# A change to a kernel

A Trainium2 kernel in Tile for eight cores. Each change is traced through the code before it is run; then its result is given, and at the end why.

## The inputs

From the reference program:

~~~python
kernel_name = 'mk_perceiver_d1_seqx_r4_b7184f'
~~~

The reference program's inputs, by name, type and shape, before any split over the cores:

~~~text
x: bfloat16 [1, 256, 256]
ctx_768: bfloat16 [1, 4096, 192]
L0_xattn_Wq: bfloat16 [256, 1024]
L0_xattn_Wk: bfloat16 [192, 1024]
L0_xattn_Wv: bfloat16 [192, 1024]
L0_xattn_Wo: bfloat16 [1024, 256]
L0_xattn_bo: bfloat16 [256]
L0_attn_w_attn: bfloat16 [256, 288]
L0_attn_w_proj: bfloat16 [256, 256]
L0_ffn_router_w: bfloat16 [256, 8]
L0_ffn_router_b: bfloat16 [8]
L0_ffn_routed_w1: bfloat16 [8, 256, 128]
L0_ffn_routed_w3: bfloat16 [8, 256, 128]
L0_ffn_routed_w2: bfloat16 [8, 128, 256]
L0_ffn_shared_w1: bfloat16 [2, 256, 128]
L0_ffn_shared_w3: bfloat16 [2, 256, 128]
L0_ffn_shared_w2: bfloat16 [2, 128, 256]
~~~

## The kernel

This version passes the check below.

~~~python
import concourse.bass as bass
from concourse import mybir
BF = mybir.dt.bfloat16
F32 = mybir.dt.float32
ACTF = mybir.ActivationFunctionType
ALU = mybir.AluOpType
AX = mybir.AxisListType
NCORES = 8
T = 256
TOK = T // NCORES
EPS = 1e-5
NEG = -30000.0
def input_shard_spec():
    heads = (None, ("core_a", "core_b", "hbm"))
    return {"L0_xattn_Wq": heads, "L0_xattn_Wk": heads, "L0_xattn_Wv": heads}
def kernel(tc, ins, outs):
    nc = tc.nc
    x, ctx, out = ins["x"], ins["ctx_768"], outs[0]
    Wq, Wk, Wv = ins["L0_xattn_Wq"], ins["L0_xattn_Wk"], ins["L0_xattn_Wv"]
    Wo, bo = ins["L0_xattn_Wo"], ins["L0_xattn_bo"]
    Wa, Wp = ins["L0_attn_w_attn"], ins["L0_attn_w_proj"]
    RW, RB = ins["L0_ffn_router_w"], ins["L0_ffn_router_b"]
    groups = [list(range(NCORES))]
    with tc.sbuf_pool(name="const", bufs=1) as cp:
        def sb(shape, dt, name):
            return cp.tile(shape, dt, name=name)
        nc.scalar.preload_act_table_set("natural_log_exp_and_others")
        xT = sb([128, 2, 256], BF, "xT")
        nc.sync.dma_start_transpose(xT[:], x[0])
        ctxT = sb([128, 3, 2048], BF, "ctxT")
        cs = ctx[0].rearrange("(n two) c -> n (two c)", two=2)
        for i in range(4):
            nc.sync.dma_start_transpose(ctxT[:, :, i * 512:(i + 1) * 512], cs[i * 512:(i + 1) * 512, :])
        wq = sb([128, 2, 128], BF, "wq")
        nc.scalar.dma_start(out=wq[:], in_=Wq.rearrange("(c p) n -> p c n", p=128))
        wk02 = sb([128, 2, 128], BF, "wk02")
        wv02 = sb([128, 2, 128], BF, "wv02")
        wk1 = sb([128, 2, 128], BF, "wk1")
        wv1 = sb([128, 2, 128], BF, "wv1")
        nc.gpsimd.memset(wk1[:], 0.0)
        nc.gpsimd.memset(wv1[:], 0.0)
        for w, w02, w1 in ((Wk, wk02, wk1), (Wv, wv02, wv1)):
            nc.scalar.dma_start(out=w1[0:64, 0, :], in_=w[128:192, :])
            nc.scalar.dma_start(out=w1[64:128, 1, :], in_=w[0:64, :])
            nc.scalar.dma_start(out=w02[:, 0, :], in_=w[0:128, :])
            nc.scalar.dma_start(out=w02[:, 1, :], in_=w[64:192, :])
        wo = sb([128, 8, 256], BF, "wo")
        nc.gpsimd.dma_start(out=wo[:], in_=Wo.rearrange("(r p) n -> p r n", p=128))
        wa = sb([128, 2, 288], BF, "wa")
        nc.gpsimd.dma_start(out=wa[:], in_=Wa.rearrange("(c p) n -> p c n", p=128))
        bob = sb([128, 2], BF, "bob")
        with nc.allow_non_contiguous_dma(reason="256 bias values"):
            nc.gpsimd.dma_start(out=bob[:], in_=bo.rearrange("(m p) -> p m", p=128))
        wp = sb([64, 4, 256], BF, "wp")
        for g in range(4):
            nc.gpsimd.dma_start(
                out=wp[g * 16:(g + 1) * 16, :, :],
                in_=Wp[g * 64:(g + 1) * 64, :].rearrange("(h d) n -> d h n", d=16))
        rwb = sb([128, 2, 8], BF, "rwb")
        nc.gpsimd.dma_start(out=rwb[:], in_=RW.rearrange("(c p) e -> p c e", p=128))
        rbb = sb([TOK, 8], BF, "rbb")
        nc.gpsimd.dma_start(out=rbb[:], in_=RB.rearrange("(o e) -> o e", o=1).to_broadcast([TOK, 8]))
        w1 = sb([128, 2, 10, 128], BF, "w1")
        w3 = sb([128, 2, 10, 128], BF, "w3")
        w2 = sb([128, 10, 256], BF, "w2")
        for c in range(2):
            for wt, rn, sn in ((w1, "L0_ffn_routed_w1", "L0_ffn_shared_w1"), (w3, "L0_ffn_routed_w3", "L0_ffn_shared_w3")):
                nc.sync.dma_start(out=wt[:, c, 0:8, :], in_=ins[rn][:, c * 128:(c + 1) * 128, :].rearrange("e p h -> p e h"))
                nc.sync.dma_start(out=wt[:, c, 8:10, :], in_=ins[sn][:, c * 128:(c + 1) * 128, :].rearrange("e p h -> p e h"))
        nc.sync.dma_start(out=w2[:, 0:8, :], in_=ins["L0_ffn_routed_w2"].rearrange("e p n -> p e n"))
        nc.sync.dma_start(out=w2[:, 8:10, :], in_=ins["L0_ffn_shared_w2"].rearrange("e p n -> p e n"))
        ones = sb([128, 128], BF, "ones")
        nc.vector.memset(ones[:], 1.0 / 256)
        half = sb([TOK, 128], BF, "half")
        nc.vector.memset(half[:], 0.5)
        epsc = sb([128, 1], F32, "epsc")
        nc.vector.memset(epsc[:], EPS)
        ident = sb([128, 128], BF, "ident")
        nc.gpsimd.memset(ident[:], 0.0)
        nc.gpsimd.affine_select(out=ident[:], in_=ident[:], pattern=[[-1, 128]], base=0, channel_multiplier=1,
                                compare_op=ALU.not_equal, fill=1.0)
        qblk = sb([128, 512], BF, "qblk")
        nc.vector.memset(qblk[:], 0.0)
        vaug = sb([128, 32, 2, 65], BF, "vaug")
        nc.gpsimd.memset(vaug[:], 1.0)
        maskf = sb([128, 2, 256], BF, "maskf")
        nc.gpsimd.memset(maskf[:], 0.0)
        nc.gpsimd.affine_select(out=maskf[:], in_=maskf[:], pattern=[[-128, 2], [1, 256]], base=0, channel_multiplier=-1,
                                compare_op=ALU.is_ge, fill=NEG)
        hm = sb([128, 8, TOK], BF, "hm")
        nc.gpsimd.memset(hm[:], 1.0)
        nc.gpsimd.affine_select(out=hm[:], in_=hm[:], pattern=[[-16, 8], [0, TOK]], base=0, channel_multiplier=1,
                                compare_op=ALU.is_ge, fill=0.0)
        nc.gpsimd.affine_select(out=hm[:], in_=hm[:], pattern=[[16, 8], [0, TOK]], base=15, channel_multiplier=-1,
                                compare_op=ALU.is_ge, fill=0.0)
        v2aug = sb([128, 2, 17], BF, "v2aug")
        nc.vector.memset(v2aug[:], 1.0)
        pid = nc.vector.partition_id()
        masko = sb([128, 2, TOK], BF, "masko")
        nc.vector.tensor_copy(masko[:], maskf[:, :, bass.ds(pid * TOK, TOK)])
        bof = sb([128, 2], F32, "bof")
        nc.vector.tensor_copy(bof[:], bob[:])
        xb = sb([128, 2, TOK], F32, "xb")
        for m in range(2):
            nc.vector.tensor_scalar(out=xb[:, m, :], in0=xT[:, m, bass.ds(pid * TOK, TOK)], scalar1=bof[:, m:m + 1],
                                    scalar2=None, op0=ALU.add)
        wkr = sb([128, 2, 2, 8, 16], BF, "wkr")
        for b in range(2):
            nc.gpsimd.tensor_copy(wkr[:, :, b], wa[:, :, 256 + 16 * b:272 + 16 * b].unsqueeze(2).to_broadcast([128, 2, 8, 16]))
        rwf = sb([128, 2, 8], F32, "rwf")
        nc.vector.tensor_copy(rwf[:], rwb[:])
        rbf = sb([TOK, 8], F32, "rbf")
        nc.vector.tensor_copy(rbf[:], rbb[:])
        kT = sb([128, 2, 2048], BF, "kT")
        oT = sb([128, 256], BF, "oT")
        oall = sb([128, 8, TOK], BF, "oall")
        kv = sb([128, 2, TOK], BF, "kv")
        kvall = sb([128, 2, 8, TOK], BF, "kvall")
        ob = sb([TOK, 256], BF, "ob")
        oball = sb([TOK, 8, 256], BF, "oball")
        with tc.collective(replica_groups=groups, shared_outs=[oall[:], kvall[:], oball[:]], sems=3) as cc:
            with tc.psum_pool(name="pa", bufs=1) as pa, tc.sbuf_pool(name="wrk", bufs=3) as wk:
                stat = pa.tile([128, 512], F32, name="stat", tag="misc")
                for c in range(2):
                    nc.tensor.matmul(stat[:, 0:256], ones[:], xT[:, c, :], start=(c == 0), stop=(c == 1))
                xc = sb([128, 2, 256], BF, "xc")
                for c in range(2):
                    nc.vector.tensor_tensor(out=xc[:, c, :], in0=xT[:, c, :], in1=stat[:, 0:256], op=ALU.subtract)
                xsq = sb([128, 2, 256], BF, "xsq")
                nc.vector.tensor_tensor(out=xsq[:], in0=xc[:], in1=xc[:], op=ALU.mult)
                for c in range(2):
                    nc.tensor.matmul(stat[:, 256:512], ones[:], xsq[:, c, :], start=(c == 0), stop=(c == 1))
                rstd = sb([128, 256], F32, "rstd")
                nc.scalar.activation(rstd[:], stat[:, 256:512], ACTF.Ln, bias=epsc[:])
                nc.scalar.activation(rstd[:], rstd[:], ACTF.Exp, scale=-0.5)
                qp = pa.tile([128, 256], F32, name="qp", tag="misc")
                for c in range(2):
                    nc.tensor.matmul(qp[:], wq[:, c, :], xc[:, c, :], start=(c == 0), stop=(c == 1))
                for h in range(2):
                    r = slice(64 * h, 64 * h + 64)
                    nc.vector.tensor_tensor(out=qblk[r, 256 * h:256 * h + 256], in0=qp[r, :], in1=rstd[r, :], op=ALU.mult)
                av = pa.tile([128, 4, 65], F32, name="av", tag="av")
                first = True
                for i in range(4):
                    n = slice(i * 512, (i + 1) * 512)
                    for eo in range(2):
                        kp = pa.tile([128, 512], F32, name="kp", tag="kvp", bufs=2)
                        nc.tensor.matmul(kp[:], wk02[:, eo, :], ctxT[:, 2 * eo, n], start=True, stop=False)
                        nc.tensor.matmul(kp[:], wk1[:, eo, :], ctxT[:, 1, n], start=False, stop=True)
                        nc.vector.tensor_copy(kT[:, eo, n], kp[:])
                    for jj in range(2):
                        vp = pa.tile([128, 2, 2, 128], F32, name="vp", tag="kvp", bufs=2)
                        for j2 in range(2):
                            j = i * 4 + jj * 2 + j2
                            pn = slice(j * 128, (j + 1) * 128)
                            nc.tensor.matmul(vp[:, j2], ctxT[:, 1, pn], wv1[:], start=(j2 == 0), stop=False, skip_group_check=True)
                            nc.tensor.matmul(vp[:, j2, 0], ctxT[:, 0, pn], wv02[:, 0, :], start=False, stop=False, skip_group_check=True)
                            nc.tensor.matmul(vp[:, j2, 1], ctxT[:, 2, pn], wv02[:, 1, :], start=False, stop=(j2 == 1), skip_group_check=True)
                        t0 = (i * 4 + jj * 2) * 2
                        nc.vector.tensor_copy(vaug[:, t0:t0 + 4, :, 0:64],
                                              vp[:].rearrange("p a b (h d) -> p (a b) h d", h=2))
                    for jj in range(4):
                        j = i * 4 + jj
                        pn = slice(j * 128, (j + 1) * 128)
                        sc = pa.tile([128, 2, 512], F32, name="sc", tag="sc", bufs=2)
                        for eo in range(2):
                            nc.tensor.matmul(sc[:, eo], kT[:, eo, pn], qblk[:], start=True, stop=True)
                        P = wk.tile([128, 2, 2, 256], BF, name="P")
                        nc.scalar.activation(P[:].rearrange("p a h q -> p a (h q)"), sc[:], ACTF.Exp, scale=0.125)
                        for eo in range(2):
                            for qt in range(2):
                                for h in range(2):
                                    last = j == 15 and eo == 1 and qt == 1 and h == 1
                                    nc.tensor.matmul(av[:, qt * 2 + h], P[:, eo, h, qt * 128:(qt + 1) * 128],
                                                     vaug[:, 2 * j + eo, h, :], start=first, stop=last, skip_group_check=True)
                                    first = False
                rl = sb([128, 4], F32, "rl")
                nc.vector.reciprocal(rl[:], av[:, :, 64])
                on = sb([128, 4, 64], BF, "on")
                nc.vector.tensor_tensor(out=on[:], in0=av[:, :, 0:64], in1=rl[:].unsqueeze(2).to_broadcast([128, 4, 64]), op=ALU.mult)
                otp = pa.tile([128, 256], BF, name="otp", tag="misc")
                for qt in range(2):
                    nc.tensor.transpose(otp[:, qt * 128:(qt + 1) * 128], on[:, 2 * qt:2 * qt + 2, :].rearrange("p a d -> p (a d)"), ident[:])
                nc.vector.tensor_copy(oT[:], otp[:])
            cc.remote_dma_broadcast_einops(oall[:], oT[:].rearrange("p (s c) -> p s c", s=8), remote_sem=cc.sems[0],
                                           rearrange="R p S c -> S p R c")
            cc.wait_inc(cc.sems[0], 16, acquire=[oall[:]])
            with tc.psum_pool(name="pb", bufs=1) as pb:
                x1p = pb.tile([128, 2, TOK], F32, name="x1p", tag="a")
                for m in range(2):
                    for r in range(8):
                        nc.tensor.matmul(x1p[:, m, :], wo[:, r, m * 128:(m + 1) * 128], oall[:, r, :], start=(r == 0), stop=(r == 7))
                x1T = sb([128, 2, TOK], F32, "x1T")
                x1b = sb([128, 2, TOK], BF, "x1b")
                nc.vector.tensor_tensor(out=x1b[:], in0=x1p[:], in1=xb[:], op=ALU.add)
                nc.vector.tensor_tensor(out=x1T[:], in0=x1p[:], in1=xb[:], op=ALU.add)
                def layernorm(src, srcb, tag):
                    st = pb.tile([128, 2, TOK], F32, name="st" + tag, tag="st")
                    for c in range(2):
                        nc.tensor.matmul(st[:, 0], ones[:], srcb[:, c, :], start=(c == 0), stop=(c == 1))
                    c_ = sb([128, 2, TOK], F32, "c" + tag)
                    nc.vector.tensor_tensor(out=c_[:], in0=src[:], in1=st[:, 0:1].to_broadcast([128, 2, TOK]), op=ALU.subtract)
                    sq = sb([128, 2, TOK], BF, "sq" + tag)
                    nc.vector.tensor_tensor(out=sq[:], in0=c_[:], in1=c_[:], op=ALU.mult)
                    st2 = pb.tile([128, TOK], F32, name="sv" + tag, tag="st")
                    for c in range(2):
                        nc.tensor.matmul(st2[:], ones[:], sq[:, c, :], start=(c == 0), stop=(c == 1))
                    rs = sb([128, TOK], F32, "rs" + tag)
                    nc.scalar.activation(rs[:], st2[:], ACTF.Ln, bias=epsc[:])
                    nc.scalar.activation(rs[:], rs[:], ACTF.Exp, scale=-0.5)
                    return c_, rs
                c1, rs1 = layernorm(x1T, x1b, "1")
                xn1 = sb([128, 2, TOK], BF, "xn1")
                nc.vector.tensor_tensor(out=xn1[:], in0=c1[:], in1=rs1[:].unsqueeze(1).to_broadcast([128, 2, TOK]), op=ALU.mult)
                kvp = pb.tile([128, 2, TOK], F32, name="kvp2", tag="b")
                for b in range(2):
                    for c in range(2):
                        nc.tensor.matmul(kvp[:, b], wkr[:, c, b].rearrange("p r d -> p (r d)"), xn1[:, c, :], start=(c == 0), stop=(c == 1))
                nc.vector.tensor_copy(kv[:], kvp[:])
                cc.remote_dma_broadcast_einops(kvall[:], kv[:], remote_sem=cc.sems[1], repeat="R p b c -> S p b R c")
                qp2 = pb.tile([128, 2, TOK], F32, name="qp2", tag="a")
                for m in range(2):
                    for c in range(2):
                        nc.tensor.matmul(qp2[:, m], wa[:, c, m * 128:(m + 1) * 128], xn1[:, c, :], start=(c == 0), stop=(c == 1))
                qb2 = sb([128, 2, 8, TOK], BF, "qb2")
                for m in range(2):
                    nc.vector.tensor_tensor(out=qb2[:, m], in0=hm[:], in1=qp2[:, m:m + 1, :].to_broadcast([128, 8, TOK]), op=ALU.mult)
                s2 = pb.tile([128, 2, 512], F32, name="s2", tag="s2")
                for kc in range(2):
                    nc.tensor.matmul(s2[:, kc], ident[:], masko[:, kc:kc + 1, :].to_broadcast([128, 16, TOK]), start=True, stop=False, skip_group_check=True)
                cc.wait_inc(cc.sems[1], 16, acquire=[kvall[:]])
                P2 = sb([128, 2, 512], BF, "P2")
                for kc in range(2):
                    for m in range(2):
                        nc.tensor.matmul(s2[:, kc, m * 256:(m + 1) * 256], kvall[:, 0, kc * 4:(kc + 1) * 4, :].rearrange("p r c -> p (r c)"),
                                         qb2[:, m].rearrange("p h q -> p (h q)"), start=False, stop=(m == 1), skip_group_check=True)
                    nc.scalar.activation(P2[:, kc], s2[:, kc], ACTF.Exp, scale=0.25)
                vtp = pb.tile([128, 2, 16], BF, name="vtp", tag="b")
                for kc in range(2):
                    nc.tensor.transpose(vtp[:, kc], kvall[0:16, 1, kc * 4:(kc + 1) * 4, :].rearrange("p r c -> p (r c)"), ident[0:16, 0:16])
                nc.vector.tensor_copy(v2aug[:, :, 0:16], vtp[:])
                av2 = pb.tile([128, 4, 17], F32, name="av2", tag="a")
                for kc in range(2):
                    for g in range(4):
                        nc.tensor.matmul(av2[:, g], P2[:, kc, g * 128:(g + 1) * 128], v2aug[:, kc, :], start=(kc == 0 and g == 0),
                                         stop=(kc == 1 and g == 3), skip_group_check=True)
                rl2 = sb([128, 4], F32, "rl2")
                nc.vector.reciprocal(rl2[:], av2[:, :, 16])
                yn = sb([128, 4, 16], BF, "yn")
                nc.vector.tensor_tensor(out=yn[:], in0=av2[:, :, 0:16], in1=rl2[:].unsqueeze(2).to_broadcast([128, 4, 16]), op=ALU.mult)
                ytp = pb.tile([64, 128], BF, name="ytp", tag="b")
                nc.tensor.transpose(ytp[:], yn[:].rearrange("p g d -> p (g d)"), ident[:])
                yT = sb([64, 4, TOK], BF, "yT")
                nc.vector.tensor_copy(yT[:].rearrange("p h q -> p (h q)"), ytp[:])
                x2p = pb.tile([128, 2, TOK], F32, name="x2p", tag="a")
                for m in range(2):
                    for h in range(4):
                        nc.tensor.matmul(x2p[:, m], wp[:, h, m * 128:(m + 1) * 128], yT[:, h, :], start=(h == 0), stop=(h == 3))
                x2T = sb([128, 2, TOK], F32, "x2T")
                x2b = sb([128, 2, TOK], BF, "x2b")
                nc.vector.tensor_tensor(out=x2b[:], in0=x2p[:], in1=x1T[:], op=ALU.add)
                nc.vector.tensor_tensor(out=x2T[:], in0=x2p[:], in1=x1T[:], op=ALU.add)
                c2, rs2 = layernorm(x2T, x2b, "2")
                xn2 = sb([128, 2, TOK], BF, "xn2")
                nc.vector.tensor_tensor(out=xn2[:], in0=c2[:], in1=rs2[:].unsqueeze(1).to_broadcast([128, 2, TOK]), op=ALU.mult)
                xn2f = sb([128, 2, TOK], F32, "xn2f")
                nc.vector.tensor_tensor(out=xn2f[:], in0=c2[:], in1=rs2[:].unsqueeze(1).to_broadcast([128, 2, TOK]), op=ALU.mult)
                lgp = pb.tile([TOK, 8], F32, name="lgp", tag="b")
                for c in range(2):
                    nc.tensor.matmul(lgp[:], xn2f[:, c, :], rwf[:, c, :], start=(c == 0), stop=(c == 1))
                h1 = pb.tile([128, 10, TOK], F32, name="h1", tag="h1")
                h3 = pb.tile([128, 10, TOK], F32, name="h3", tag="h3")
                for wt, hp in ((w1, h1), (w3, h3)):
                    for e in range(10):
                        for c in range(2):
                            nc.tensor.matmul(hp[:, e], wt[:, c, e, :], xn2[:, c, :], start=(c == 0), stop=(c == 1))
                lg = sb([TOK, 8], F32, "lg")
                nc.vector.tensor_tensor(out=lg[:], in0=lgp[:], in1=rbf[:], op=ALU.add)
                mx = sb([TOK, 8], F32, "mx")
                nc.vector.max(out=mx[:], in_=lg[:])
                mid = sb([TOK, 1], F32, "mid")
                nc.vector.tensor_scalar(out=mid[:], in0=mx[:, 0:1], scalar1=mx[:, 1:2], scalar2=-0.5, op0=ALU.add, op1=ALU.mult)
                th = sb([TOK, 8], F32, "th")
                nc.scalar.activation(th[:], lg[:], ACTF.Tanh, bias=mid[:])
                msk = sb([TOK, 8], F32, "msk")
                nc.vector.tensor_scalar(out=msk[:], in0=lg[:], scalar1=mx[:, 1:2], scalar2=None, op0=ALU.is_ge)
                gt = sb([TOK, 8], F32, "gt")
                nc.vector.scalar_tensor_tensor(out=gt[:], in0=th[:], scalar=1.0, in1=msk[:], op0=ALU.add, op1=ALU.mult)
                gd = sb([TOK, 8, TOK], BF, "gd")
                nc.vector.tensor_tensor(out=gd[:], in0=gt[:].unsqueeze(2).to_broadcast([TOK, 8, TOK]),
                                        in1=ident[0:TOK, 0:TOK].unsqueeze(1).to_broadcast([TOK, 8, TOK]), op=ALU.mult)
                gp = pb.tile([128, 8, TOK], F32, name="gp", tag="st")
                nc.tensor.matmul(gp[:], half[:], gd[:], start=True, stop=True)
                s1 = sb([128, 10, TOK], F32, "s1")
                nc.scalar.activation(s1[:], h1[:], ACTF.Silu)
                hh = sb([128, 10, TOK], BF, "hh")
                hx = sb([128, 8, TOK], F32, "hx")
                nc.vector.tensor_tensor(out=hh[:, 8:10], in0=s1[:, 8:10], in1=h3[:, 8:10], op=ALU.mult)
                nc.vector.tensor_tensor(out=hx[:], in0=s1[:, 0:8], in1=h3[:, 0:8], op=ALU.mult)
                nc.vector.tensor_tensor(out=hh[:, 0:8], in0=hx[:], in1=gp[:], op=ALU.mult)
                op = pb.tile([TOK, 256], F32, name="op", tag="a")
                for c in range(2):
                    nc.tensor.matmul(op[:, c * 128:(c + 1) * 128], x2b[:, c, :], ident[:], start=(c == 0), stop=False, skip_group_check=True)
                for k, e in enumerate((8, 9, 0, 1, 2, 3, 4, 5, 6, 7)):
                    nc.tensor.matmul(op[:], hh[:, e, :], w2[:, e, :], start=False, stop=(k == 9), skip_group_check=True)
                nc.vector.tensor_copy(ob[:], op[:])
                cc.remote_dma_broadcast_einops(oball[:], ob[:], remote_sem=cc.sems[2], repeat="R p c -> S p R c")
                cc.wait_inc(cc.sems[2], 16, acquire=[oball[:]])
        nc.sync.dma_start(out=out[0].rearrange("(r p) c -> p r c", p=TOK), in_=oball[:])
~~~

## The check

Each version is built for the chip and then run in the instruction-level simulator with its race detector on. The run must end, and the outputs must be finite and agree with the reference within bounds. A version can fail by a data race, a semaphore race, a deadlock, NaN or inf, wrong values, a read of memory that it has not written, or a refusal by the build. The simulator fills memory that was never written with NaN and refuses most reads of bytes that still belong to an earlier tile. Tile gives a tile its slot at its first write; tiles of one tag take their slots in the order in which the code first writes them, while other ready work may be reordered; a deadlock over slots is found when the kernel is built. The race detector takes semaphore waits and drains, with what follows from them, as order. Queue order serves between TensorE's matmuls and transposes, except in the row-tile case below; on another engine it does not order a compute instruction's write after an earlier compute instruction's read, whatever the distance. It also counts as data races, when nothing orders them, two engines on one PSUM bank and 32-partition quadrant, reads included; two matmuls from different row tiles of one tiling mode into one bank and quadrant; and two Pool instructions in which different Q7 cores both read or both write the same 16 partitions, the cores being counted from each operand's start partition. A wait on an engine's compute instruction covers its earlier compute instructions. Most reads of SBUF or PSUM bytes last written under another tensor's name are refused, padding included.

## Change 1, to the kernel above

~~~diff
--- before.py
+++ after.py
@@ -29,21 +29,47 @@
         nc.sync.dma_start_transpose(xT[:], x[0])
         ctxT = sb([128, 3, 2048], BF, "ctxT")
         cs = ctx[0].rearrange("(n two) c -> n (two c)", two=2)
-        for i in range(4):
-            nc.sync.dma_start_transpose(ctxT[:, :, i * 512:(i + 1) * 512], cs[i * 512:(i + 1) * 512, :])
+        for lo, hi in ((0, 256), (256, 512), (512, 1024), (1024, 1536), (1536, 2048)):
+            nc.sync.dma_start_transpose(ctxT[:, :, lo:hi], cs[lo:hi, :])
+        def rows02(w):
+            a = w[:, :]
+            return bass.AP(tensor=a.tensor, offset=a.offset, ap=[[128, 128], [64 * 128, 2], [1, 128]])
         wq = sb([128, 2, 128], BF, "wq")
         nc.scalar.dma_start(out=wq[:], in_=Wq.rearrange("(c p) n -> p c n", p=128))
         wk02 = sb([128, 2, 128], BF, "wk02")
         wv02 = sb([128, 2, 128], BF, "wv02")
-        wk1 = sb([128, 2, 128], BF, "wk1")
-        wv1 = sb([128, 2, 128], BF, "wv1")
-        nc.gpsimd.memset(wk1[:], 0.0)
-        nc.gpsimd.memset(wv1[:], 0.0)
-        for w, w02, w1 in ((Wk, wk02, wk1), (Wv, wv02, wv1)):
-            nc.scalar.dma_start(out=w1[0:64, 0, :], in_=w[128:192, :])
-            nc.scalar.dma_start(out=w1[64:128, 1, :], in_=w[0:64, :])
-            nc.scalar.dma_start(out=w02[:, 0, :], in_=w[0:128, :])
-            nc.scalar.dma_start(out=w02[:, 1, :], in_=w[64:192, :])
+        wk1 = sb([128, 128], BF, "wk1")
+        wv1 = sb([128, 128], BF, "wv1")
+        for w, w02, w1_, eng in ((Wk, wk02, wk1, nc.scalar), (Wv, wv02, wv1, nc.gpsimd)):
+            eng.dma_start(out=w1_[0:64, :], in_=w[128:192, :])
+            eng.dma_start(out=w1_[64:128, :], in_=w[0:64, :])
+            eng.dma_start(out=w02[:], in_=rows02(w))
+        ones = sb([128, 128], BF, "ones")
+        nc.vector.memset(ones[:], 1.0 / 256)
+        half = sb([TOK, 128], BF, "half")
+        nc.vector.memset(half[:], 0.5)
+        epsc = sb([128, 1], F32, "epsc")
+        nc.vector.memset(epsc[:], EPS)
+        ident = sb([128, 128], BF, "ident")
+        nc.gpsimd.memset(ident[:], 0.0)
+        nc.gpsimd.affine_select(out=ident[:], in_=ident[:], pattern=[[-1, 128]], base=0, channel_multiplier=1,
+                                compare_op=ALU.not_equal, fill=1.0)
+        vaug = sb([128, 32, 2, 65], BF, "vaug")
+        nc.vector.memset(vaug[:, :, :, 64:65], 1.0)
+        zz = sb([128, 512], BF, "zz")
+        nc.vector.memset(zz[:], 0.0)
+        maskf = sb([128, 2, 256], BF, "maskf")
+        nc.gpsimd.memset(maskf[:], 0.0)
+        nc.gpsimd.affine_select(out=maskf[:], in_=maskf[:], pattern=[[-128, 2], [1, 256]], base=0, channel_multiplier=-1,
+                                compare_op=ALU.is_ge, fill=NEG)
+        hm = sb([128, 8, TOK], BF, "hm")
+        nc.gpsimd.memset(hm[:], 1.0)
+        nc.gpsimd.affine_select(out=hm[:], in_=hm[:], pattern=[[-16, 8], [0, TOK]], base=0, channel_multiplier=1,
+                                compare_op=ALU.is_ge, fill=0.0)
+        nc.gpsimd.affine_select(out=hm[:], in_=hm[:], pattern=[[16, 8], [0, TOK]], base=15, channel_multiplier=-1,
+                                compare_op=ALU.is_ge, fill=0.0)
+        v2aug = sb([128, 2, 17], BF, "v2aug")
+        nc.vector.memset(v2aug[:], 1.0)
         wo = sb([128, 8, 256], BF, "wo")
         nc.gpsimd.dma_start(out=wo[:], in_=Wo.rearrange("(r p) n -> p r n", p=128))
         wa = sb([128, 2, 288], BF, "wa")
@@ -69,32 +95,6 @@
                 nc.sync.dma_start(out=wt[:, c, 8:10, :], in_=ins[sn][:, c * 128:(c + 1) * 128, :].rearrange("e p h -> p e h"))
         nc.sync.dma_start(out=w2[:, 0:8, :], in_=ins["L0_ffn_routed_w2"].rearrange("e p n -> p e n"))
         nc.sync.dma_start(out=w2[:, 8:10, :], in_=ins["L0_ffn_shared_w2"].rearrange("e p n -> p e n"))
-        ones = sb([128, 128], BF, "ones")
-        nc.vector.memset(ones[:], 1.0 / 256)
-        half = sb([TOK, 128], BF, "half")
-        nc.vector.memset(half[:], 0.5)
-        epsc = sb([128, 1], F32, "epsc")
-        nc.vector.memset(epsc[:], EPS)
-        ident = sb([128, 128], BF, "ident")
-        nc.gpsimd.memset(ident[:], 0.0)
-        nc.gpsimd.affine_select(out=ident[:], in_=ident[:], pattern=[[-1, 128]], base=0, channel_multiplier=1,
-                                compare_op=ALU.not_equal, fill=1.0)
-        qblk = sb([128, 512], BF, "qblk")
-        nc.vector.memset(qblk[:], 0.0)
-        vaug = sb([128, 32, 2, 65], BF, "vaug")
-        nc.gpsimd.memset(vaug[:], 1.0)
-        maskf = sb([128, 2, 256], BF, "maskf")
-        nc.gpsimd.memset(maskf[:], 0.0)
-        nc.gpsimd.affine_select(out=maskf[:], in_=maskf[:], pattern=[[-128, 2], [1, 256]], base=0, channel_multiplier=-1,
-                                compare_op=ALU.is_ge, fill=NEG)
-        hm = sb([128, 8, TOK], BF, "hm")
-        nc.gpsimd.memset(hm[:], 1.0)
-        nc.gpsimd.affine_select(out=hm[:], in_=hm[:], pattern=[[-16, 8], [0, TOK]], base=0, channel_multiplier=1,
-                                compare_op=ALU.is_ge, fill=0.0)
-        nc.gpsimd.affine_select(out=hm[:], in_=hm[:], pattern=[[16, 8], [0, TOK]], base=15, channel_multiplier=-1,
-                                compare_op=ALU.is_ge, fill=0.0)
-        v2aug = sb([128, 2, 17], BF, "v2aug")
-        nc.vector.memset(v2aug[:], 1.0)
         pid = nc.vector.partition_id()
         masko = sb([128, 2, TOK], BF, "masko")
         nc.vector.tensor_copy(masko[:], maskf[:, :, bass.ds(pid * TOK, TOK)])
@@ -119,8 +119,13 @@
         ob = sb([TOK, 256], BF, "ob")
         oball = sb([TOK, 8, 256], BF, "oball")
         with tc.collective(replica_groups=groups, shared_outs=[oall[:], kvall[:], oball[:]], sems=3) as cc:
-            with tc.psum_pool(name="pa", bufs=1) as pa, tc.sbuf_pool(name="wrk", bufs=3) as wk:
-                stat = pa.tile([128, 512], F32, name="stat", tag="misc")
+            with tc.psum_pool(name="pa", bufs=1) as pa, tc.sbuf_pool(name="wrk", bufs=4) as wk, \
+                    tc.manual_schedule(engines={mybir.EngineType.PE}):
+                stq = pa.tile([128, 2, 512], F32, name="stq", tag="av")
+                for _ in range(6):
+                    nc.tensor.matmul(stq[:, 1, :], zz[:, 0:128], zz[:], start=True, stop=True)
+                stat = stq[:, 0, :]
+                qp = stq[:, 1, 0:256]
                 for c in range(2):
                     nc.tensor.matmul(stat[:, 0:256], ones[:], xT[:, c, :], start=(c == 0), stop=(c == 1))
                 xc = sb([128, 2, 256], BF, "xc")
@@ -128,59 +133,81 @@
                     nc.vector.tensor_tensor(out=xc[:, c, :], in0=xT[:, c, :], in1=stat[:, 0:256], op=ALU.subtract)
                 xsq = sb([128, 2, 256], BF, "xsq")
                 nc.vector.tensor_tensor(out=xsq[:], in0=xc[:], in1=xc[:], op=ALU.mult)
+                def project(u, tag):
+                    ps = pa.tile([128, 2, 512], F32, name="kvp", tag=tag, bufs=2 if tag == "sc" else 1)
+                    n = slice(u * 256, (u + 1) * 256)
+                    tiles = [slice(u * 256 + 128 * t, u * 256 + 128 * t + 128) for t in range(2)]
+                    half_ = (slice(0, 64), slice(64, 128))
+                    for eo in range(2):
+                        nc.tensor.matmul(ps[:, eo, 0:256], wk1[half_[eo], :], ctxT[half_[eo], 1, n], start=True, stop=False, skip_group_check=True)
+                    for t in range(2):
+                        for eo in range(2):
+                            nc.tensor.matmul(ps[:, eo, 256 + 128 * t:384 + 128 * t], ctxT[half_[eo], 1, tiles[t]], wv1[half_[eo], :],
+                                             start=False, stop=False, skip_group_check=True)
+                    for eo in range(2):
+                        nc.tensor.matmul(ps[:, eo, 0:256], wk02[:, eo, :], ctxT[:, 2 * eo, n], start=False, stop=False, skip_group_check=True)
+                    for eo in range(2):
+                        for t in range(2):
+                            nc.tensor.matmul(ps[:, eo, 256 + 128 * t:384 + 128 * t], ctxT[:, 2 * eo, tiles[t]], wv02[:, eo, :],
+                                             start=False, stop=(t == 1), skip_group_check=True)
+                    nc.vector.tensor_copy(kT[:, :, n], ps[:, :, 0:256])
+                    vdst = vaug[:, 4 * u:4 * u + 4, :, 0:64].rearrange("p (t e) h d -> p e t h d", e=2)
+                    vsrc = ps[:, :, 256:512].rearrange("p e (t h d) -> p e t h d", t=2, h=2)
+                    for eo in range(2):
+                        if u < 3:
+                            nc.scalar.copy(vdst[:, eo], vsrc[:, eo])
+                        else:
+                            nc.vector.tensor_copy(vdst[:, eo], vsrc[:, eo])
+                project(0, "kvp")
                 for c in range(2):
                     nc.tensor.matmul(stat[:, 256:512], ones[:], xsq[:, c, :], start=(c == 0), stop=(c == 1))
                 rstd = sb([128, 256], F32, "rstd")
                 nc.scalar.activation(rstd[:], stat[:, 256:512], ACTF.Ln, bias=epsc[:])
                 nc.scalar.activation(rstd[:], rstd[:], ACTF.Exp, scale=-0.5)
-                qp = pa.tile([128, 256], F32, name="qp", tag="misc")
-                for c in range(2):
-                    nc.tensor.matmul(qp[:], wq[:, c, :], xc[:, c, :], start=(c == 0), stop=(c == 1))
-                for h in range(2):
-                    r = slice(64 * h, 64 * h + 64)
-                    nc.vector.tensor_tensor(out=qblk[r, 256 * h:256 * h + 256], in0=qp[r, :], in1=rstd[r, :], op=ALU.mult)
-                av = pa.tile([128, 4, 65], F32, name="av", tag="av")
-                first = True
-                for i in range(4):
-                    n = slice(i * 512, (i + 1) * 512)
-                    for eo in range(2):
-                        kp = pa.tile([128, 512], F32, name="kp", tag="kvp", bufs=2)
-                        nc.tensor.matmul(kp[:], wk02[:, eo, :], ctxT[:, 2 * eo, n], start=True, stop=False)
-                        nc.tensor.matmul(kp[:], wk1[:, eo, :], ctxT[:, 1, n], start=False, stop=True)
-                        nc.vector.tensor_copy(kT[:, eo, n], kp[:])
-                    for jj in range(2):
-                        vp = pa.tile([128, 2, 2, 128], F32, name="vp", tag="kvp", bufs=2)
-                        for j2 in range(2):
-                            j = i * 4 + jj * 2 + j2
-                            pn = slice(j * 128, (j + 1) * 128)
-                            nc.tensor.matmul(vp[:, j2], ctxT[:, 1, pn], wv1[:], start=(j2 == 0), stop=False, skip_group_check=True)
-                            nc.tensor.matmul(vp[:, j2, 0], ctxT[:, 0, pn], wv02[:, 0, :], start=False, stop=False, skip_group_check=True)
-                            nc.tensor.matmul(vp[:, j2, 1], ctxT[:, 2, pn], wv02[:, 1, :], start=False, stop=(j2 == 1), skip_group_check=True)
-                        t0 = (i * 4 + jj * 2) * 2
-                        nc.vector.tensor_copy(vaug[:, t0:t0 + 4, :, 0:64],
-                                              vp[:].rearrange("p a b (h d) -> p (a b) h d", h=2))
-                    for jj in range(4):
-                        j = i * 4 + jj
-                        pn = slice(j * 128, (j + 1) * 128)
-                        sc = pa.tile([128, 2, 512], F32, name="sc", tag="sc", bufs=2)
-                        for eo in range(2):
-                            nc.tensor.matmul(sc[:, eo], kT[:, eo, pn], qblk[:], start=True, stop=True)
-                        P = wk.tile([128, 2, 2, 256], BF, name="P")
-                        nc.scalar.activation(P[:].rearrange("p a h q -> p a (h q)"), sc[:], ACTF.Exp, scale=0.125)
-                        for eo in range(2):
-                            for qt in range(2):
-                                for h in range(2):
-                                    last = j == 15 and eo == 1 and qt == 1 and h == 1
-                                    nc.tensor.matmul(av[:, qt * 2 + h], P[:, eo, h, qt * 128:(qt + 1) * 128],
-                                                     vaug[:, 2 * j + eo, h, :], start=first, stop=last, skip_group_check=True)
-                                    first = False
-                rl = sb([128, 4], F32, "rl")
-                nc.vector.reciprocal(rl[:], av[:, :, 64])
-                on = sb([128, 4, 64], BF, "on")
-                nc.vector.tensor_tensor(out=on[:], in0=av[:, :, 0:64], in1=rl[:].unsqueeze(2).to_broadcast([128, 4, 64]), op=ALU.mult)
-                otp = pa.tile([128, 256], BF, name="otp", tag="misc")
+                for c in range(2):
+                    nc.tensor.matmul(qp, wq[:, c, :], xc[:, c, :], start=(c == 0), stop=(c == 1))
+                qT = sb([128, 256], BF, "qT")
+                nc.vector.tensor_tensor(out=qT[:], in0=qp, in1=rstd[:], op=ALU.mult)
+                project(1, "sc")
+                project(2, "sc")
+                av = pa.tile([128, 2, 512], F32, name="av", tag="av")
+                avv = av[:, :, 0:130].rearrange("p h (q d) -> p h q d", q=2)
+                sc, P = {}, {}
+                def scores(k):
+                    sc[k] = pa.tile([128, 2, 2, 256], F32, name="sc", tag="sc", bufs=2)
+                    for eo in range(2):
+                        for h in range(2):
+                            r = slice(64 * h, 64 * h + 64)
+                            nc.tensor.matmul(sc[k][:, h, eo], kT[r, eo, k * 128:(k + 1) * 128], qT[r, :], start=True, stop=True, skip_group_check=True)
+                    P[k] = wk.tile([128, 2, 2, 256], BF, name="P")
+                    nc.scalar.activation(P[k][:], sc[k][:], ACTF.Exp, scale=0.125)
+                def attend(k, step):
+                    swap = (k + step) % 2
+                    for eo in range(2):
+                        for qt in range(2):
+                            for rt in range(2):
+                                h = rt ^ swap
+                                r = slice(64 * rt, 64 * rt + 64)
+                                nc.tensor.matmul(avv[:, h, qt], P[k][r, h, eo, qt * 128:(qt + 1) * 128], vaug[r, 2 * k + eo, h, :],
+                                                 start=(k == 0 and step == 0 and eo == 0 and qt == 0),
+                                                 stop=(k == 15 and step == 1 and eo == 1 and qt == 1), skip_group_check=True)
+                scores(0)
+                scores(1)
+                for k in range(16):
+                    attend(k, 0)
+                    if k + 2 < 16:
+                        scores(k + 2)
+                    attend(k, 1)
+                    if k % 2 == 0 and 3 + k // 2 < 8:
+                        project(3 + k // 2, "kvp")
+                rl = sb([128, 2, 2], F32, "rl")
+                nc.vector.reciprocal(rl[:], avv[:, :, :, 64])
+                on = sb([128, 2, 2, 64], BF, "on")
+                nc.vector.tensor_tensor(out=on[:].rearrange("p q h d -> p h q d"), in0=avv[:, :, :, 0:64],
+                                        in1=rl[:].unsqueeze(3).to_broadcast([128, 2, 2, 64]), op=ALU.mult)
+                otp = pa.tile([128, 256], BF, name="otp", tag="kvp")
                 for qt in range(2):
-                    nc.tensor.transpose(otp[:, qt * 128:(qt + 1) * 128], on[:, 2 * qt:2 * qt + 2, :].rearrange("p a d -> p (a d)"), ident[:])
+                    nc.tensor.transpose(otp[:, qt * 128:(qt + 1) * 128], on[:, qt].rearrange("p a d -> p (a d)"), ident[:])
                 nc.vector.tensor_copy(oT[:], otp[:])
             cc.remote_dma_broadcast_einops(oall[:], oT[:].rearrange("p (s c) -> p s c", s=8), remote_sem=cc.sems[0],
                                            rearrange="R p S c -> S p R c")
~~~

### Trace

1. Hunks in order.
 - Hunk 1: the context transpose becomes five pieces (256, 256, 512, 512, 512 columns). `rows02` builds an AP for `wk02`/`wv02`. `wk1`/`wv1` shrink to [128, 128] without a memset. Constants move up, `zz` is new, and only column 64 of `vaug` is preset.
 - Hunk 2: the constants' old place, with `qblk`, is removed.
 - Hunk 3: `wrk` has bufs=4, PE follows a manual schedule, and `stq` (2 banks, tag "av") holds `stat` and `qp` after six warm-up matmuls.
 - Hunk 4: `project` (2 banks, tag "kvp" or "sc"), `qT`, `scores` and `attend` on 64-row operands, `av` as [128, 2, 512], a new `on` layout, and `otp` in tag "kvp".

2. Transpose pieces: 0–256, 256–512, 512–1024, 1024–1536, 1536–2048 cover all 2048 columns once, on one queue. This closes.

3. Does `rows02` fetch the old rows? `ap=[[128, 128], [64 * 128, 2], [1, 128]]` gives row p + 64c, 128 elements. Slot 0 is rows 0..127 and slot 1 is rows 64..191, matching `w[0:128]` and `w[64:192]`. The step of 64 rows is on the DRAM side, so the partition rule for SBUF is not touched. It rests on a row pitch of 128 in each core's shard; the loader of shards is left out, but the 128-wide tiles agree.

4. Is anything in `wk1` or `wv1` unwritten now that the memsets are gone? Rows 0..63 come from `w[128:192, :]` and rows 64..127 from `w[0:64, :]`, so all 128 rows are written. The old zero halves were multiplied away. Now `wk1[half_[eo], :]` meets `ctxT[half_[eo], 1, n]`: eo=0 uses rows 0..63 and eo=1 rows 64..127, as before. This closes.

5. PSUM space in `pa`: "av" 1×2 banks, "kvp" 1×2, "sc" 2×2. The sum is 8 banks, exactly full. `otp` is 512 bytes in the "kvp" slot. Pool `pb` opens after `pa` closes. This fits.

6. Slot order. `stq` takes "av" first; its last reader is the `qT` product, ahead of `av`'s first write in `attend(0, 0)`. `project(1)` and `project(2)` take the two "sc" slots, and `scores(0)` and `scores(1)` wait for their evacuations on DVE and ACT. Neither evacuation needs a later PE instruction. `scores(2)` needs sc[0] released by exp(0), which `attend(0, 0)` has already waited for through P[0]. "kvp" project(3) waits for project(0)'s copies. Is there a cycle? None is seen.

7. Is K ready in time? `project(3)` at k=0 writes keys 768..1023, which are tiles 6 and 7; `scores(6)` comes at k=4. `project(7)` at k=8 gives tiles 14 and 15; `scores(14)` comes at k=12. `vaug` index 4u+2t+e equals 2(2u+t)+e, what `attend` reads as `2 * k + eo`. This closes.

8. Accumulation in `project`: `start=True` on `ps[:, eo, 0:256]` clears bank eo. The V columns 256..511 then find clear bits and overwrite; later matmuls add. Row tile 0 writes only bank 0 and row tile 64 only bank 1, so no two row tiles meet in a bank. The K=128 matmuls that follow are another tiling mode. The check's row-tile clause names one mode, so this place is not the clause's case.

9. `scores`: `sc[k][:, h, eo]` is bank h (2×256×4 = 2048 bytes) and `r` is row tile h. Bank 0 sees only rows 0..63, bank 1 only rows 64..127. The second `start=True` in a bank clears bits, not data, and nothing adds afterwards. The block-zero `qblk` was needed only for full K; `qT[r, :]` selects the head instead. This closes.

10. `attend` values: P is [key, h, eo, q], the operand rows `r` split the keys in halves, and `h = rt ^ swap` over the two steps covers each (half, head) pair once. `start` at k=0, step=0, eo=0, qt=0 hits both banks, one per h; qt=1 and step 1 then overwrite or add. The numbers would be right if the writes were ordered.

11. Are they ordered? `avv[:, h, qt]` lies in bank h of `av`, all four quadrants. By hand:
 - k=0, step 0: swap=0, so row tile 0 writes bank 0 and row tile 64 writes bank 1. Step 1: swap=1, so row tile 0 writes bank 1 and row tile 64 writes bank 0.
 - k=1, step 0: swap=1, the same pairing. The pairing therefore changes between the steps of each k.
 - k=14: swap 0, then 1, with no `scores` between because `k + 2 < 16` is false. The last matmul of step 0 is row tile 64 into bank 1; the very next is row tile 0 into bank 1.
 - k=15: swap 1 then 0, the last of step 0 being row tile 64 into bank 0, followed at once by row tile 0 into bank 0.

12. Could a semaphore wait lie between? In step 1 the operands `P[k]` and `vaug` for tile k were already waited for in step 0, so step 1 requires no new result. For k=0..13, `scores(k + 2)` stands between; its slot wait is on exp(k), which step 0 had also waited for. A wait on exp(k+1) covers PE work up to `scores(k+1)`, which precedes `attend(k, 0)`. None covers step 0 of the same k. At k=14 and 15 there is no instruction between at all.

13. Does Tile add order for writes to the same tile? Between two TensorE instructions it relies on queue order, which suffices except across row tiles. `manual_schedule` only fixes PE's order. The Trainium skill's PSUM page says different row tiles may not access one bank at the same time, that software must synchronize them, and that two such writes into one bank × quadrant raised the collision error. The tensor engine page says matmuls end in program order, but end order does not keep concurrent tiles from writing in one cycle. The suspicion stands.

14. Remaining places. `stq` bank 1 is written by the warm-up from `zz`, which is memset first, and `qp` restarts with `start=True`. DVE and ACT both read a `project` tile's banks, but they are different engines on one tensor, which Tile serializes. `on` as [p, q, h, d] flattens per qt to h·64+d, as before. `rl` reads column 64 of each (h, q), inside 0..129. These close.

15. Weighing: values, space, slots and first writes close. The fault met is in `av`, where from k=0 each switch of `swap` puts a second row tile into a bank and quadrant with no wait, plainest at k=14 and 15. This holds on every schedule, since PE order is fixed. The forecast is a PSUM bank conflict reported as a data race.

Verdict before the run: it fails with a data race (chance of passing: 12 in 100).

### Result

The version failed with a data race.

~~~text
concourse.bass_interp.WorkerRaceCondition: Worker process crashed during simulation: 1 (exit code 1), 2 (exit code 1), 3 (exit code 1), 4 (exit code 1), 5 (exit code 1), 6 (exit code 1), 7 (exit code 1), 8 (exit code 1)
Worker 1 raised bass_rust.PsumBankConflict: PSUM bank conflict (core 0): PE WRITE(av_277) and the earlier PE WRITE(av_277) both use PSUM bank 1, partitions 0-31, and nothing orders them: the earlier instruction is PE instruction #128 and engine PE is only synchronized with PE instructions through #104. PSUM collision: two Tensor Engine matmuls from different row tiles (stationary operands at SBUF partitions 64 and 0, tiling mode 64x128) write the same PSUM bank quadrant (partitions 0-127 and 0-127) without ordering. The PE array runs different row tiles of one tiling mode concurrently; on trn2 [cut]
Prior Instruction I-299 :  PE Matmult out=[dt.float32@av_277_set+577:[[1024, 128], [1, 65]]] in=[dt.bfloat16@vaug_129_set+266435:[[4160, 64], [1, 65]], dt.bfloat16@P_283_set+66432:[[1024, 64], [1, 128]]] start_tensor_calc=False stop_tensor_calc=False tile_size=(64, 128) tile_position=(64, 0) ldweights=False  layer=timed_kernel
Current Instruction I-307 :  PE Matmult out=[dt.float32@av_277_set+512:[[1024, 128], [1, 65]]] in=[dt.bfloat16@vaug_129_set+65:[[4160, 64], [1, 65]], dt.bfloat16@P_283_set+512:[[1024, 64], [1, 128]]] start_tensor_calc=False stop_tensor_calc=False tile_size=(64, 128) tile_position=(0, 0) ldweights=False  layer=timed_kernel
Prior Instruction Traceback:
File "kernel.py", line 197, in kernel
attend(k, 0)
File "kernel.py", line 191, in attend
nc.tensor.matmul(avv[:, h, qt], P[k][r, h, eo, qt * 128:(qt + 1) * 128], vaug[r, 2 * k + eo, h, :],
~~~

## Trying a fix

Step 11 found it: at k=0, PE #128 (I-307, row tile 0) follows I-299 (row tile 64) into `av` bank 1, PE synchronized only through #104. The repair gives each row tile its own bank, keeping both heads' partial sums there, then adds the banks.

~~~diff
--- before.py
+++ after.py
@@ -172,5 +172,5 @@
                 project(2, "sc")
                 av = pa.tile([128, 2, 512], F32, name="av", tag="av")
-                avv = av[:, :, 0:130].rearrange("p h (q d) -> p h q d", q=2)
+                avv = av[:, :, 0:260].rearrange("p r (h q d) -> p r h q d", h=2, q=2)
                 sc, P = {}, {}
                 def scores(k):
@@ -189,5 +189,5 @@
                                 h = rt ^ swap
                                 r = slice(64 * rt, 64 * rt + 64)
-                                nc.tensor.matmul(avv[:, h, qt], P[k][r, h, eo, qt * 128:(qt + 1) * 128], vaug[r, 2 * k + eo, h, :],
+                                nc.tensor.matmul(avv[:, rt, h, qt], P[k][r, h, eo, qt * 128:(qt + 1) * 128], vaug[r, 2 * k + eo, h, :],
                                                  start=(k == 0 and step == 0 and eo == 0 and qt == 0),
                                                  stop=(k == 15 and step == 1 and eo == 1 and qt == 1), skip_group_check=True)
@@ -202,7 +202,11 @@
                         project(3 + k // 2, "kvp")
                 rl = sb([128, 2, 2], F32, "rl")
-                nc.vector.reciprocal(rl[:], avv[:, :, :, 64])
+                avs = sb([128, 2, 2, 65], F32, "avs")
+                avf = avs[:].rearrange("p h q d -> p (h q d)")
+                nc.vector.tensor_copy(avf, av[:, 0, 0:260])
+                nc.vector.tensor_tensor(out=avf, in0=avf, in1=av[:, 1, 0:260], op=ALU.add)
+                nc.vector.reciprocal(rl[:], avs[:, :, :, 64])
                 on = sb([128, 2, 2, 64], BF, "on")
-                nc.vector.tensor_tensor(out=on[:].rearrange("p q h d -> p h q d"), in0=avv[:, :, :, 0:64],
+                nc.vector.tensor_tensor(out=on[:].rearrange("p q h d -> p h q d"), in0=avs[:, :, :, 0:64],
                                         in1=rl[:].unsqueeze(3).to_broadcast([128, 2, 2, 64]), op=ALU.mult)
                 otp = pa.tile([128, 256], BF, name="otp", tag="kvp")
~~~

Bank `rt` now receives only row tile 64·rt, whatever `swap` is. The first matmul in each bank still has `start=True`; the other head's columns find clear bits and overwrite. The bank holds 260 fp32 values, 1040 bytes, so PSUM stays at 8 banks, and `avs` adds 1040 bytes per partition of SBUF. The add takes one PSUM input. `project` and `scores` already separate row tiles by bank. A later hidden fault is the main risk. Chance of passing: 87 in 100.

The patched version passed the check.

The run confirms that one bank per row tile removes the conflict and keeps the values within bounds; the patched version was not run on a chip. The patch cures the fault and keeps the order of the PE calls and the alternation of row tiles within them, giving up 1040 bytes per partition and adding a copy and an add. The try's "PE #128 (I-307, row tile 0)" is false: "the earlier instruction is PE instruction #128", which is I-299.

## Why change 1 failed

The deciding rule, in the message and on the PSUM page of the Trainium skill, is that different row tiles of one tiling mode may not write one bank and quadrant unordered. Before the change, the `av` matmuls used full 128-row operands, so no two row tiles met there. A chip can be harmed too: for such writes the page measured error 1004 from four fp32 columns per matmul, and these write 65; this kernel's own spacing was not measured.

The trace in hindsight. Steps 11 to 13 decided it and hold: they name the pairing, the missing wait and the rule. The trace called k=14 and 15 plainest; the detector already stopped at k=0, with `scores(2)` standing between, which step 12 had covered. Step 3 rested on the left-out shard loader for the 128-element row pitch, and step 13's remark that `manual_schedule` only fixes PE's order rested on unseen builder code. The patched version leaves `rows02`, `project` and `scores`, and the order of the calls, unchanged, so the simulator accepts them there; the closures in steps 3, 8 and 9 hold in that run, without settling the chip.

To carry over. When matmuls are split over row tiles, list for every PSUM bank and 32-partition quadrant which row tiles of one tiling mode write it; where a second row tile writes it, look for a wait that covers the last write of one tile, or an explicit drain, before the first of the other, since TensorE queue order is not enough.
